# A change to a kernel

A Trainium2 kernel in raw Bass. Each change is traced through the code before it is run; then its result is given, and at the end why.

## The inputs

From the reference program:

~~~python
kernel_name = 'mk_cond_resid_d4_seqx_r4_b38c88'
~~~

The reference program's inputs, by name, type and shape:

~~~text
x: float32 [128, 64, 256]
cond_1024: float32 [128, 256]
itok_BxS_2_50255: int32 [128, 64]
L0_cond_W_z: float32 [256, 256]
L0_cond_U_z: float32 [256, 256]
L0_cond_C_z: float32 [256, 256]
L0_cond_b_z: float32 [256]
L0_cond_W_r: float32 [256, 256]
L0_cond_U_r: float32 [256, 256]
L0_cond_C_r: float32 [256, 256]
L0_cond_b_r: float32 [256]
L0_cond_W: float32 [256, 256]
L0_cond_U: float32 [256, 256]
L0_cond_C: float32 [256, 256]
L0_cond_b: float32 [256]
L1_cond_time_maa_k: float32 [256]
L1_cond_time_maa_r: float32 [256]
L1_cond_w_recept: float32 [256, 256]
L1_cond_w_key: float32 [16, 256, 512]
L1_cond_w_value: float32 [16, 512, 256]
L2_cond_W: float32 [256, 512]
L2_cond_b: float32 [256]
L2_cond_alpha: float32 [256]
L3_cond_Wx: float32 [256, 256]
L3_cond_Wh: float32 [256, 256]
L3_cond_b: float32 [256]
~~~

## The kernel

This version passes the check below. Parts that the changes do not touch are left out, as marked.

~~~python
import numpy as np
from contextlib import ExitStack
import concourse.bass as bass
import concourse.mybir as mybir
F32 = mybir.dt.float32
F32R = mybir.dt.float32r
I32 = mybir.dt.int32
ALU = mybir.AluOpType
ACT = mybir.ActivationFunctionType
AX = mybir.AxisListType
P = 128
B, T, D = 128, 64, 256
K = D // P
W = K * B
NP = T // 2
E, F = 16, 512
C = B * T // E
FT = F // P
ST = C // P
NSLOT = E * C
HASH = 5099 % E
NVEC = 8
V_BZ, V_BR, V_BH, V_MK, V_MR, V_B2, V_AL, V_B3 = range(NVEC)
C_R, C_Z, C_H = range(3)
U_R, U_Z, U_H, L2_H, L3_H = range(5)
S_R, S_Z, S_H, S_REC, S_L2, S_L3 = range(6)
HI, LO = 0, 1
AHEAD = 4
EARLY = 4
RA = 10
def wait_past(eng, sem, count):
    if not isinstance(count, int) or count > 0:
        eng.wait_ge(sem, count)
def exists(m, end=NP, start=0):
    return not isinstance(m, int) or start <= m < end
def build(nc, x, cond, ids, cmats, mats, smats, vecs, w_key, w_value, out, rows, yrows):
    with ExitStack() as ctx:
        scope = [ctx]
        def sb(name, shape, dt=F32):
            return scope[0].enter_context(nc.sbuf_tensor(name, shape, dt))
        def sem(name):
            return ctx.enter_context(nc.semaphore(name))
        bank = [ctx.enter_context(nc.psum_tensor(f"bank{i}", [P, 512], F32)) for i in range(8)]
        def pair_of(bk):
            return bk[:, :].rearrange("p (o s b) -> p o s b", o=K, s=2)
        xs = sb("xs", [P, (T + 1) * W])
        wm = sb("wm", [P, 5, K, D])
        wr = sb("wr", [P, 6, 2, K, D], F32R)
        vec = sb("vec", [P, NVEC, K])
        ident = sb("ident", [P, P])
        slot_i = sb("slot_i", [P, T], I32)
        idx = sb("idx", [P, 4], I32)
        rr = sb("rr", [P, EARLY, 2 * W])
        dx2 = [sb("dx2", [P, 2 * W])]
        xr = [sb("xr", [P, 2 * W])]
        xrs = [sb("xrs", [P, 2, 2, K, B], F32R)]
        phases = ctx.enter_context(ExitStack())
        scope[0] = phases
# ... lines 59 to 88 left out
            row = sb("row", [P, 4, D])
# ... lines 90 to 95 left out
            yo = sb("yo", [P, 2, ST, D])
# ... lines 97 to 103 left out
            yrow = sb("yrow", [P, 4, D])
            x2s = sb("x2s", [P, 2, 2, K, B], F32R)
            x3s = sb("x3s", [P, 2, 2, K, B], F32R)
            h2 = sb("h2", [P, 2, W])
            h3 = sb("h3", [P, 4, W])
            leak = sb("leak", [P, K])
            g2 = sb("g2", [P, W])
# ... lines 111 to 123 left out
        proj_mm = [sem(f"proj_mm_{g}") for g in "rzh"]
        cond_in = [sem(f"cond_in_{g}") for g in "rzh"]
        r_mm, z_mm, c_mm = sem("r_mm"), sem("z_mm"), sem("c_mm")
        r_sig, z_sig, c_tanh = sem("r_sig"), sem("z_sig"), sem("c_tanh")
        rh_ready, wh_ready, ph_ready = sem("rh_ready"), sem("wh_ready"), sem("ph_ready")
        x1_ready, dx_ready, xk_ready = sem("x1_ready"), sem("dx_ready"), sem("xk_ready")
        tr_mm, row_ready, idx_ready = sem("tr_mm"), sem("row_ready"), sem("idx_ready")
        scat = [sem(f"scat{i}") for i in range(4)]
        kv_in = [sem("kv_in0"), sem("kv_in1")]
        ein_in = [sem("ein_in0"), sem("ein_in1")]
        key_hi, value_hi, key_lo, value_lo = sem("key_hi"), sem("value_hi"), sem("key_lo"), sem("value_lo")
        einT_mm, ein_hi, ein_lo = sem("einT_mm"), sem("ein_hi"), sem("ein_lo")
        h_mm, rel_ready, sq_ready = sem("h_mm"), sem("rel_ready"), sem("sq_ready")
        hid_hi, hid_lo = sem("hid_hi"), sem("hid_lo")
        o_mm, o_ready = sem("o_mm"), sem("o_ready")
        y_out = [sem("y_out0"), sem("y_out1")]
        idy_ready = sem("idy_ready")
        gath = [sem(f"gath{i}") for i in range(4)]
        dx2_ready, xr_ready, xr_hi, xr_lo = sem("dx2_ready"), sem("xr_ready"), sem("xr_hi"), sem("xr_lo")
        rec_mm, rec_sig, yT_mm, ry_ready = sem("rec_mm"), sem("rec_sig"), sem("yT_mm"), sem("ry_ready")
        x2_ready, x2_hi, x2_lo = sem("x2_ready"), sem("x2_hi"), sem("x2_lo")
        x3_ready, x3_hi, x3_lo = sem("x3_ready"), sem("x3_hi"), sem("x3_lo")
        x2_used, x3_used = sem("x2_used"), sem("x3_used")
        h2_ready, h3_ready = sem("h2_ready"), sem("h3_ready")
        g_mm, g_sig, gz_ready, pre_ready = sem("g_mm"), sem("g_sig"), sem("gz_ready"), sem("pre_ready")
        p3_mm, out_ready, last_stored = sem("p3_mm"), sem("out_ready"), sem("last_stored")
        stored, summed = [sem("stored0"), sem("stored1")], [sem("summed0"), sem("summed1")]
        pool_paced = sem("pool_paced")
        FIRST = 4
        def loads_of(n):
            if isinstance(n, int) and n < FIRST:
                return 16
            return (n - (FIRST - 2)) * 16
        ZPARTS = 4
        ZR = NSLOT // ZPARTS
        def at(t):
            return bass.ds(t * W + W, W)
        def pair(n, before=0):
            return bass.ds(n * 2 * W + (1 - before) * W, 2 * W)
        def half(k):
            return slice(k * B, (k + 1) * B)
        def split_of(tile):
            return lambda c, k: tile[:, c, :, k, :]
        def parity(q):
            return (q + RA) % 2
        def rr_of(n):
            if isinstance(n, int) and n < EARLY:
                return rr[:, n, :]
            return rr_on[:, bass.ds((n - EARLY) * 2 * W, 2 * W)]
        def over_pairs(eng, pair_c):
            for n in range(-AHEAD, 4):
                pair_c(n, n % 2, n // 2, True)
            full = (NP - RA - 1) // 2
            with eng.Fori(2, full) as i:
                pair_c(2 * i, 0, i, True)
                pair_c(2 * i + 1, 1, i, True)
            for n in range(2 * full, 2 * full + 2):
                pair_c(n, n % 2, n // 2, True)
            with eng.Fori(full + 1, NP // 2 - 2) as i:
                pair_c(2 * i, 0, i, False)
                pair_c(2 * i + 1, 1, i, False)
            for n in range(NP - AHEAD, NP + 2):
                pair_c(n, n % 2, n // 2, True)
        block = ctx.enter_context(nc.Block())
        @block.sync
        def _(sp):
            sp.dma_start(xs[:, 0:W], cond).then_inc(c_in, 16)
            sp.dma_start(vec[:, :, :], vecs).then_inc(c_in, 16)
            sp.dma_start(xs[:, pair(0)], x[:, 0:2 * W]).then_inc(x0_in, 16)
            sp.dma_start(wsrc[:, 0:3, :, :], smats[:, 0:3, :, :]).then_inc(ws_in, 16)
            sp.dma_start(wm[:, U_R:U_H + 1, :, :], mats[:, U_R:U_H + 1, :, :]).then_inc(um_in, 16)
            sp.dma_start(xs[:, W + 2 * W:W + FIRST * 2 * W], x[:, 2 * W:FIRST * 2 * W]).then_inc(x_in, 16)
            sp.wait_ge(zeros_set, 1)
            for i in range(ZPARTS):
                sp.dma_start(rows[i * ZR:(i + 1) * ZR, :].rearrange("(p s) d -> p s d", p=P),
                             zeros[:, :].unsqueeze(1).broadcast_to([P, ZR // P, D])).then_inc(zfill, 16)
            sp.dma_start(yrows[NSLOT:NSLOT + 1, :], zeros[0:1, :]).then_inc(zfill, 16)
            with sp.Fori(FIRST, NP) as n:
                sp.wait_ge(x_in, loads_of(n) - 16)
                sp.dma_start(xs[:, pair(n)], x[:, bass.ds(n * 2 * W, 2 * W)]).then_inc(x_in, 16)
            sp.dma_start(wsrc[:, 3:6, :, :], smats[:, 3:6, :, :]).then_inc(wrest_in, 16)
            sp.dma_start(wm[:, L2_H:L3_H + 1, :, :], mats[:, L2_H:L3_H + 1, :, :]).then_inc(wrest_in, 16)
            def load_kv(e, u):
                sp.dma_start(wkv[:, u, 0, :], w_key[:, bass.ds(e * K * F, K * F)]).then_inc(kv_in[u], 16)
                sp.dma_start(wkv[:, u, 1, :], w_value[:, bass.ds(e * FT * D, FT * D)]).then_inc(kv_in[u], 16)
            def load_rows(e, u):
                sp.dma_start(ein[:, :, :],
                             rows[bass.ds(e * C, C), :].rearrange("(s p) d -> p s d", p=P)).then_inc(ein_in[u], 16)
            def store(e, u):
                sp.wait_ge(o_ready, (e + 1) * 2)
                sp.dma_start(yrows[bass.ds(e * C, C), :].rearrange("(s p) d -> p s d", p=P),
                             yo[:, u, :, :]).then_inc(y_out[u], 16)
            load_kv(0, 0)
            load_kv(1, 1)
            for u in range(4):
                sp.wait_ge(scat[u], 16 * (T // 4))
            load_rows(0, 0)
            sp.wait_ge(einT_mm, K)
            load_rows(1, 1)
            with sp.Fori(1, E // 2) as n:
                for u in range(2):
                    sp.wait_ge(key_lo, 2 * n + u - 1)
                    sp.wait_ge(value_lo, 2 * n + u - 1)
                    load_kv(2 * n + u, u)
                    sp.wait_ge(einT_mm, (2 * n + u) * K)
                    load_rows(2 * n + u, u)
                    store(2 * n + u - 2, u)
            for e in range(E - 2, E):
                store(e, e % 2)
            def store_x3(n, q, i):
                wait_past(sp, stored[q], i * 16)
                sp.wait_ge(x3_ready, 2 * n + 2)
                sp.dma_start(out[:, bass.ds(n * 2 * W, 2 * W)], xs[:, pair(n)]).then_inc(stored[q], 16)
            store_x3(0, 0, 0)
            store_x3(1, 1, 0)
# ... lines 239 to 242 left out
            sp.wait_ge(out_ready, 1)
            sp.dma_start(out[:, (NP - 1) * 2 * W:NP * 2 * W], xs[:, pair(NP - 1)]).then_inc(last_stored, 16)
            sp.wait_ge(summed[0], 16 * (NP // 2))
            sp.wait_ge(summed[1], 16 * (NP // 2 - 1))
            sp.wait_ge(stored[0], 16 * (NP // 2))
            sp.wait_ge(stored[1], 16 * (NP // 2 - 1))
            sp.wait_ge(last_stored, 16)
        @block.tensor
        def _(pe):
            gates = [bank[0:2], bank[2:4], bank[4:6]]
            MISC, TR = bank[6], bank[7]
            def prod32(dst, w, rhs, start=False, ready=None):
                for k in range(K):
                    if ready:
                        pe.wait_ge(ready[0], ready[1] + k + 1)
                    for o in range(K):
                        mm = pe.matmul(dst(o), w[:, k, o * P:(o + 1) * P], rhs(k),
                                       start=start and o == 0 and k == 0, stop=k == K - 1, skip_group_check=True)
                return mm
            def receptance(n, p, bk, banks):
                pe.wait_ge(xr_lo, n + 1)
                wait_past(pe, rec_sig, n + 1 - banks)
                prod_split(bk, S_REC, split_of(xrs[p])).then_inc(rec_mm, 1)
            def prod_split(bk, m, rhs, first=0, last=6 * K):
                passes = [(o, k, a, b) for o in range(K) for k in range(K) for a, b in ((HI, HI), (HI, LO), (LO, HI))]
                for o, k, a, b in passes[first:last]:
                    mm = pe.matmul(pair_of(bk)[:, o, :, :], wr[:, m, a, k, o * P:(o + 1) * P], rhs(b, k),
                                   start=(o, k, a, b) == (0, 0, HI, HI), stop=False, skip_group_check=True)
                return mm
            def step_of(bk, s):
                return lambda o: pair_of(bk)[:, o, s, :]
            def keep_warm(count, w, bk=5):
                for _ in range(count):
                    pe.matmul(bank[bk][:, 0:P], w[:, 0:P], w[:, 0:P], start=True, stop=True)
# ... lines 277 to 336 left out
            TT, HB, OB = bank[0:2], bank[2:4], bank[4:8]
            def turn_in(e, u, n):
                pe.wait_ge(ein_in[u], (n + 1) * 16)
                wait_past(pe, ein_lo, e * K)
                for k in range(K):
                    for s in range(ST):
                        mm = pe.transpose(TT[k][:, s * P:(s + 1) * P], ein[:, s, k * P:(k + 1) * P], ident[:, :])
                    mm.then_inc(einT_mm, 1)
            def hidden(e, u):
                pe.wait_ge(key_lo, e + 1)
                for f in range(FT):
                    wait_past(pe, rel_ready, e * FT + f - 1)
                    for k in range(K):
                        if f == 0:
                            pe.wait_ge(ein_lo, e * K + k + 1)
                        for a, b in ((HI, HI), (HI, LO), (LO, HI)):
                            mm = pe.matmul(HB[f % 2][:, :], wkr[:, u, a, k, f * P:(f + 1) * P], einr[:, b, k, :],
                                           start=k == 0 and (a, b) == (HI, HI), stop=k == K - 1 and a == LO)
                    mm.then_inc(h_mm, 1)
            def project(e, u):
                pe.wait_ge(value_lo, e + 1)
                wait_past(pe, o_ready, (e - 1) * 2)
                for f in range(FT):
                    pe.wait_ge(hid_lo, e * FT + f + 1)
                    for s in range(ST):
                        for a, b in ((HI, HI), (HI, LO), (LO, HI)):
                            mm = pe.matmul(OB[2 * u + s // 2][:, (s % 2) * D:(s % 2 + 1) * D],
                                           hidr[:, a, f, s * P:(s + 1) * P], wvr[:, u, b, f, :],
                                           start=f == 0 and s % 2 == 0 and (a, b) == (HI, HI),
                                           stop=f == FT - 1 and a == LO, skip_group_check=True)
                mm.then_inc(o_mm, 1)
            def experts(i, last=False):
                for u in range(2):
                    hidden(2 * i + u, u)
                    if not (last and u):
                        turn_in(2 * i + u + 1, 1 - u, i + u)
                    project(2 * i + u, u)
            for n in range(2, EARLY):
                receptance(n, 0, MISC, 1)
            turn_in(0, 0, 0)
            pe.wait_ge(rec_sig, EARLY)
            experts(0)
            with pe.Fori(1, E // 2 - 1) as i:
                experts(i)
            experts(E // 2 - 1, last=True)
            G, Q, REC, Y = bank[0:2], bank[2:4], bank[4:6], bank[6:8]
            def turn_y(n, q, s, count):
                if s == 0:
                    wait_past(pe, ry_ready, n - 1)
                pe.wait_ge(gath[2 * q + s], count * 16)
                for k in range(K):
                    mm = pe.transpose(Y[q][:, s * W + k * B:s * W + (k + 1) * B],
                                      yrow[:, 2 * q + s, k * P:(k + 1) * P], ident[:, :])
                mm.then_inc(yT_mm, 1)
            def proj2(n, q):
                pe.wait_ge(x2_lo, n + 1)
                prod_split(G[q], S_L2, split_of(x2s)).then_inc(x2_used, 1)
            def proj3(n, q):
                pe.wait_ge(x3_lo, n + 1)
                prod_split(Q[q], S_L3, split_of(x3s)).then_inc(x3_used, 1)
            def step3(t, q, s):
                pe.wait_ge(h3_ready, t + 1)
                prod32(step_of(Q[q], s), wm[:, L3_H, :, :], lambda k: h3[:, (2 * q + s - 1) % 4, half(k)])\
                    .then_inc(p3_mm, 1)
            def step2(t, q, s):
                prod32(step_of(G[q], s), wm[:, L2_H, :, :], lambda k: h2[:, 1 - s, half(k)],
                       ready=(h2_ready, 2 * t)).then_inc(g_mm, 1)
            def pair_c(n, q, i, ahead):
                if isinstance(n, int) and n in (-2, -1):
                    keep_warm(3, ident, 0)
                full = ahead and exists(n + RA)
                if exists(n):
                    step2(2 * n, q, 0)
                if exists(n + 1):
                    proj2(n + 1, 1 - q)
                if exists(n + 3):
                    turn_y(n + 3, 1 - q, 0, i + 2 + q)
                    if full:
                        turn_y(n + 3, 1 - q, 1, i + 2 + q)
                if exists(n - 2):
                    step3(2 * n - 3, q, 1)
                if exists(n):
                    step2(2 * n + 1, q, 1)
                if exists(n - 1):
                    proj3(n - 1, 1 - q)
                if exists(n + 3) and not full:
                    turn_y(n + 3, 1 - q, 1, i + 2 + q)
                if ahead and exists(n + RA, start=RA):
                    receptance(n + RA, parity(q), REC[parity(q)], 2)
                if exists(n - 1):
                    step3(2 * n - 2, 1 - q, 0)
            pe.wait_ge(o_ready, (E - 1) * 2)
            for n in range(EARLY, RA):
                receptance(n, n % 2, REC[n % 2], 2)
            pe.wait_ge(o_ready, E * 2)
            over_pairs(pe, pair_c)
        @block.scalar
        def _(act):
            def own_wait():
                act.wait_ge(zeros_set, 1)
            act.dma_start(id_i[:, :], ids).then_inc(id_in, 16)
            for m in (C_R, C_Z, C_H):
                act.dma_start(wc[:, m, :, :], cmats[:, m, :, :]).then_inc(cm_in[m], 16)
            act.wait_ge(zeros_set, 1)
            act.activation(warm[:, :], zeros[:, 0:1], ACT.Sigmoid).then_inc(warmed, 1)
            gates = [bank[0:2], bank[2:4], bank[4:6]]
            MISC, TR = bank[6], bank[7]
            def split_matrix(m):
                act.activation(wr[:, m, HI, :, :], wsrc[:, m, :, :], ACT.Copy).then_inc(ws_hi, 1)
            def split_x(n, q):
# ... lines 447 to 452 left out
                act.activation(xsp[:, q, HI, :, :, :].rearrange("p s k b -> p (s k b)"),
                               xs[:, pair(n)], ACT.Copy).then_inc(x_hi, 1)
            def row_out(t, u, sent):
                act.wait_ge(tr_mm, t + 1)
# ... lines 457 to 468 left out
            def high_xr(n, src, p, bufs):
                act.wait_ge(xr_ready, n + 1)
                wait_past(act, rec_mm, n + 1 - bufs)
                act.activation(xrs[p][:, HI, :, :, :].rearrange("p s k b -> p (s k b)"), xr[src][:, :], ACT.Copy)\
                   .then_inc(xr_hi, 1)
            def receptance(n, bk):
                own_wait()
                act.wait_ge(rec_mm, n + 1)
                act.activation(rr_of(n).rearrange("p (s k b) -> p k s b", s=2, k=K), pair_of(bk), ACT.Sigmoid)\
                   .then_inc(rec_sig, 1)
# ... lines 479 to 494 left out
            def pair_a(n, q, i):
                for s in range(2):
                    t = 2 * n + s
                    for g, (dst, f, mm, done) in enumerate(((rg, ACT.Sigmoid, r_mm, r_sig),
                                                            (zg, ACT.Sigmoid, z_mm, z_sig),
                                                            (hh, ACT.Tanh, c_mm, c_tanh))):
                        act.wait_ge(mm, t + 1)
                        act.activation(dst[:, :, :], pair_of(gates[g][q])[:, :, s, :], f).then_inc(done, 1)
                        if g == 1 and s == 0 and exists(n + 2):
                            split_x(n + 2, q)
                    if exists(t - 1, end=T):
                        row_out(t - 1, (2 * q + s - 1) % 4, i - 1 if q == s == 0 else i)
                    if isinstance(t, int):
                        spare(t)
# ... lines 509 to 535 left out
            TT, HB, OB = bank[0:2], bank[2:4], bank[4:8]
            def split_in(e):
                for k in range(K):
                    act.wait_ge(einT_mm, e * K + k + 1)
                    if k == 0:
                        wait_past(act, h_mm, e * FT)
                    act.activation(einr[:, HI, k, :], TT[k][:, :], ACT.Copy).then_inc(ein_hi, 1)
            def high_sq(e, f):
                act.wait_ge(sq_ready, e * FT + f + 1)
                act.activation(hidr[:, HI, f, :], hsq[:, f % 2, :], ACT.Copy).then_inc(hid_hi, 1)
            def expert(e, u, sent, ahead, last=False):
                if not last:
                    high_value(e + 1, 1 - u, sent + u)
                for f in range(FT):
                    act.wait_ge(h_mm, e * FT + f + 1)
                    wait_past(act, sq_ready, e * FT + f - 1)
                    act.activation(hrel[:, f % 2, :], HB[f % 2][:, :], ACT.Relu).then_inc(rel_ready, 1)
                    if f > 0:
                        high_sq(e, f - 1)
                high_sq(e, FT - 1)
                if not last:
                    split_in(e + 1)
                if isinstance(e, int) and e == 0:
                    high_xr(EARLY, 0, 0, 1)
                if ahead is not None:
                    high_key(e + 2, u, ahead)
                if last:
                    act.wait_ge(value_lo, E)
                    high_xr(EARLY + 1, 0, 1, 2)
                act.wait_ge(o_mm, e + 1)
                wait_past(act, y_out[u], sent * 16)
                for j in range(2):
                    act.activation(yo[:, u, 2 * j:2 * j + 2, :].rearrange("p s d -> p (s d)"),
                                   OB[2 * u + j][:, :], ACT.Copy).then_inc(o_ready, 1)
            split_in(0)
            expert(0, 0, 0, 1)
            expert(1, 1, 0, 1)
            with act.Fori(1, E // 2 - 1) as i:
                expert(2 * i, 0, i, i + 1)
                expert(2 * i + 1, 1, i, i + 1)
            expert(E - 2, 0, E // 2 - 1, None)
            expert(E - 1, 1, E // 2 - 1, None, last=True)
            G, Q, REC = bank[0:2], bank[2:4], bank[4:6]
            for n in range(EARLY, RA):
                receptance(n, REC[n % 2])
                if n + 2 < RA:
                    high_xr(n + 2, 1 - n % 2, n % 2, 2)
            def flat(t, c):
                return t[:, c, :, :, :].rearrange("p s k b -> p (s k b)")
            def high_x2(n):
                own_wait()
                act.wait_ge(x2_ready, n + 1)
                wait_past(act, x2_used, n)
                act.activation(flat(x2s, HI), xs[:, pair(n)], ACT.Copy).then_inc(x2_hi, 1)
            def high_x3(n):
                own_wait()
                act.wait_ge(x3_ready, 2 * n + 2)
                wait_past(act, x3_used, n)
                act.activation(flat(x3s, HI), xs[:, pair(n)], ACT.Copy).then_inc(x3_hi, 1)
            def gate2(t, q, s):
                act.wait_ge(g_mm, t + 1)
                for k in range(K):
                    act.activation(g2[:, half(k)], pair_of(G[q])[:, k, s, :], ACT.Sigmoid,
                                   bias=vec[:, V_B2, k:k + 1]).then_inc(g_sig, 1)
            def state2(t, s):
                for k in range(K):
                    act.wait_ge(pre_ready, 2 * t + k + 1)
                    act.activation(h2[:, s, half(k)], pre[:, half(k)], ACT.Tanh).then_inc(h2_ready, 1)
            def state3(t, q, s, i):
                wait_past(act, summed[q], i * 16)
# ... lines 606 to 609 left out
                a.then_inc(h3_ready, 1)
            def pair_c(n, q, i, ahead):
                if exists(n - 1):
                    high_x3(n - 1)
                if exists(n):
                    gate2(2 * n, q, 0)
                if exists(n - 2):
                    state3(2 * n - 4, q, 0, i - 1)
                if exists(n):
                    state2(2 * n, 0)
                if ahead and exists(n + RA, start=RA):
                    high_xr(n + RA, 1 - parity(q), parity(q), 2)
                if exists(n - 2):
                    state3(2 * n - 3, q, 1, i - 1)
                if exists(n):
                    gate2(2 * n + 1, q, 1)
                if exists(n + 2):
                    high_x2(n + 2)
                if exists(n):
                    state2(2 * n + 1, 1)
                if ahead and exists(n + RA, start=RA):
                    receptance(n + RA, REC[parity(q)])
            over_pairs(act, pair_c)
        @block.vector
        def _(dve):
            gates = [bank[0:2], bank[2:4], bank[4:6]]
            MISC = bank[6]
            dve.memset(zeros[:, :], 0.0).then_inc(zeros_set, 1)
            dve.memset(h[:, 0, :], 0.0).then_inc(h_ready, K)
# ... lines 639 to 676 left out
            def low(dst, src, high, done):
                dve.tensor_tensor(dst, src, high.bitcast(F32), ALU.subtract).then_inc(done, 1)
# ... lines 679 to 715 left out
            def mix_r(n, p, bufs):
                dve.wait_ge(dx2_ready, n + 1)
                wait_past(dve, xr_lo, n + 1 - bufs)
                xr3, dx3 = (v[p][:, :].rearrange("p (s k b) -> p s k b", s=2, k=K) for v in (xr, dx2))
                x3 = xs[:, pair(n)].rearrange("p (s k b) -> p s k b", s=2, k=K)
                for k in range(K):
                    a = dve.scalar_tensor_tensor(xr3[:, :, k, :], dx3[:, :, k, :], vec[:, V_MR, k:k + 1],
                                                 x3[:, :, k, :], ALU.mult, ALU.add)
                a.then_inc(xr_ready, 1)
            def deltas(n, p):
                dve.tensor_tensor(dx2[p][:, :], xs[:, pair(n, before=1)], xs[:, pair(n)], ALU.subtract)\
                   .then_inc(dx2_ready, 1)
            def low_xr(n, src, p):
                dve.wait_ge(xr_hi, n + 1)
                f = [xrs[p][:, c, :, :, :].rearrange("p s k b -> p (s k b)") for c in (HI, LO)]
                low(f[LO], xr[src][:, :], f[HI], xr_lo)
# ... lines 732 to 797 left out
            TT = bank[0:2]
# ... lines 799 to 805 left out
            def expert(e, u, key=True, last=False):
                if not last:
                    low_value(e + 1, 1 - u)
                for f in range(FT):
                    dve.wait_ge(rel_ready, e * FT + f + 1)
                    if f == 0:
                        wait_past(dve, o_mm, e)
                    wait_past(dve, hid_lo, e * FT + f - 1)
                    dve.tensor_tensor(hsq[:, f % 2, :], hrel[:, f % 2, :], hrel[:, f % 2, :], ALU.mult)\
                       .then_inc(sq_ready, 1)
                    if f > 0:
                        low_sq(e, f - 1)
                low_sq(e, FT - 1)
                if not last:
                    low_in(e + 1)
                if key and not last:
                    low_key(e + 2, u)
# ... lines 823 to 830 left out
                expert(2 * i + 1, 1)
            expert(E - 2, 0, key=False)
            expert(E - 1, 1, last=True)
            Y = bank[6:8]
            dve.wait_ge(key_lo, E)
            dve.wait_ge(value_lo, E)
            for n in range(EARLY + 1, RA):
                deltas(n + 1, n % 2)
                low_xr(n, (n + 1) % 2, n % 2)
                mix_r(n + 1, n % 2, 2)
            dve.wait_ge(y_out[0], 16 * (E // 2))
            dve.wait_ge(y_out[1], 16 * (E // 2))
            dve.tensor_scalar(leak[:, :], vec[:, V_AL, :], -1.0, 1.0, ALU.mult, ALU.add).then_inc(leak_ready, 1)
            dve.tensor_copy(h2[:, 1, :], xs[:, 0:W]).then_inc(h2_ready, K)
            dve.tensor_copy(h3[:, 3, :], xs[:, 0:W]).then_inc(h3_ready, 1)
            def flat(t, c):
                return t[:, c, :, :, :].rearrange("p s k b -> p (s k b)")
            def gate_y(n, q):
                dve.wait_ge(yT_mm, 2 * n + 2)
                dve.wait_ge(rec_sig, n + 1)
                dve.tensor_tensor(rr_of(n), Y[q][:, :], rr_of(n), ALU.mult).then_inc(ry_ready, 1)
            def low_x2(n):
                dve.wait_ge(x2_hi, n + 1)
                low(flat(x2s, LO), xs[:, pair(n)], flat(x2s, HI), x2_lo)
            def low_x3(n):
                dve.wait_ge(x3_hi, n + 1)
                low(flat(x3s, LO), xs[:, pair(n)], flat(x3s, HI), x3_lo)
            def add_y(n):
                dve.wait_ge(ry_ready, n + 1)
                dve.tensor_tensor(xs[:, pair(n)], xs[:, pair(n)], rr_of(n), ALU.add).then_inc(x2_ready, 1)
            def inner(t, s):
                for k in range(K):
                    dve.wait_ge(g_sig, 2 * t + k + 1)
                    dve.tensor_tensor(gz[:, half(k)], g2[:, half(k)], xs[:, bass.ds(t * W + W + k * B, B)], ALU.mult)\
                       .then_inc(gz_ready, 1)
                dve.wait_ge(h2_ready, 2 * t + 2)
                for k in range(K):
                    dve.wait_ge(gz_ready, 2 * t + k + 1)
                    dve.scalar_tensor_tensor(pre[:, half(k)], h2[:, 1 - s, half(k)], leak[:, k:k + 1], gz[:, half(k)],
                                             ALU.mult, ALU.add).then_inc(pre_ready, 1)
            def add_h2(t, s):
                dve.wait_ge(h2_ready, 2 * t + 4)
                dve.tensor_tensor(xs[:, at(t)], xs[:, at(t)], h2[:, s, :], ALU.add).then_inc(x3_ready, 1)
            def pair_c(n, q, i, ahead):
                if exists(n):
                    inner(2 * n, 0)
                if exists(n - 1):
                    low_x3(n - 1)
                if exists(n + 2):
                    gate_y(n + 2, q)
                if exists(n + 2):
                    add_y(n + 2)
                if exists(n):
                    add_h2(2 * n, 0)
                if ahead and exists(n + RA, start=RA):
                    low_xr(n + RA, 1 - parity(q), parity(q))
                if exists(n):
                    inner(2 * n + 1, 1)
                if exists(n + 2):
                    low_x2(n + 2)
                if exists(n):
                    add_h2(2 * n + 1, 1)
                if ahead and exists(n + RA + 1, start=RA + 1):
                    deltas(n + RA + 1, parity(q))
                if ahead and exists(n + RA + 1, start=RA + 1):
                    mix_r(n + RA + 1, parity(q), 2)
            over_pairs(dve, pair_c)
            n = NP - 1
            dve.wait_ge(h3_ready, T + 1)
            dve.tensor_tensor(xs[:, pair(n)], xs[:, pair(n)], h3[:, 2:4, :].rearrange("p s w -> p (s w)"),
                              ALU.add).then_inc(out_ready, 1)
        @block.gpsimd
        def _(pool):
            def own_wait():
                pool.wait_ge(zeros_set, 1)
            pool.iota(eidx[:, :, :], [[1, E], [0, T]], base=0, channel_multiplier=0,
                      allow_small_or_imprecise_dtypes=True).then_inc(consts, 1)
            pool.memset(carry[:, :], 1.0).then_inc(const_step, 1)
            pool.memset(lower[:, :], 1.0).then_inc(const_step, 1)
            pool.memset(ident[:, :], 0.0).then_inc(const_step, 1)
            pool.wait_ge(const_step, 3)
            carry3 = carry[:, :].rearrange("p (e t) -> p e t", t=T)
# ... lines 913 to 915 left out
                               base=0, channel_multiplier=-1).then_inc(consts, 1)
            pool.affine_select(ident[:, :], ident[:, :], pattern=[[-1, P]], compare_op=ALU.not_equal, fill=1.0,
                               base=0, channel_multiplier=1).then_inc(consts, 1)
            last_slot, zero_row = pool.to_reg(NSLOT - 1), pool.to_reg(NSLOT)
            def step_a(t, u):
                pool.wait_ge(h_ready, 2 * t + 4)
                pool.sem_inc(pool_paced, 1)
                pool.tensor_tensor(xs[:, at(t)], xs[:, at(t)], h[:, 1 - u, :], ALU.add).then_inc(x1_ready, 1)
                pool.wait_ge(x1_ready, t + 1)
                wait_past(pool, xk_ready, t - 1)
                pool.sem_inc(pool_paced, 1)
                pool.tensor_tensor(dx[:, u, :], xs[:, at(t - 1)], xs[:, at(t)], ALU.subtract).then_inc(dx_ready, 1)
            def scatter(t, u, sent):
                wait_past(pool, scat[u], sent * 16)
                pool.tensor_copy(idx[:, u:u + 1], slot_i[:, bass.ds(t, 1)]).then_inc(idx_ready, 1)
                pool.wait_ge(idx_ready, t + 1)
                pool.wait_ge(row_ready, t + 1)
                pool.sem_inc(pool_paced, 1)
                pool.indirect_dma_start(rows, bass.IndirectOffsetOnAxis(idx[:, u:u + 1], axis=0), row[:, u, :], None,
                                        bounds_check=last_slot, oob_is_err=False).then_inc(scat[u], 16)
            def deltas(n, p, bufs):
                wait_past(pool, xr_ready, n + 1 - bufs)
                own_wait()
                pool.tensor_tensor(dx2[p][:, :], xs[:, pair(n, before=1)], xs[:, pair(n)], ALU.subtract)\
                    .then_inc(dx2_ready, 1)
            def pair_a(n, q, i):
                for s in range(2):
                    t = 2 * n + s
                    if exists(t, end=T - 1):
                        step_a(t, s)
                    if isinstance(t, int) and t < 3:
                        continue
                    if isinstance(t, int) and t == 3:
                        pool.wait_ge(slots_ready, 1)
                        pool.wait_ge(zfill, 16 * (ZPARTS + 1))
                        scatter(0, 0, 0)
                        scatter(1, 1, 0)
                    scatter(t - 1, (2 * q + s - 1) % 4, i - 1 if q == s == 0 else i)
                    if isinstance(t, int) and t == T - 8:
                        deltas(0, 0, 1)
                    if isinstance(t, int) and t == T - 4:
                        deltas(1, 0, 1)
                    if isinstance(t, int) and t == T - 2:
                        deltas(2, 0, 1)
            for n in range(4):
                pair_a(n, n % 2, n // 2)
            with pool.Fori(2, NP // 2 - 2) as i:
                pair_a(2 * i, 0, i)
                pair_a(2 * i + 1, 1, i)
            for n in range(NP - 4, NP):
                pair_a(n, n % 2, n // 2)
            scatter(T - 1, 3, T // 4 - 1)
            for n in range(3, EARLY + 2):
                deltas(n, 0, 1)
            def gather(n, q, s, done):
                t, u = 2 * n + s, 2 * q + s
                wait_past(pool, gath[u], done * 16)
                wait_past(pool, yT_mm, t - 3)
                pool.tensor_copy(idx[:, u:u + 1], slot_i[:, bass.ds(t, 1)]).then_inc(idy_ready, 1)
                pool.wait_ge(idy_ready, t + 1)
                pool.sem_inc(pool_paced, 1)
                pool.indirect_dma_start(yrow[:, u, :], None, yrows, bass.IndirectOffsetOnAxis(idx[:, u:u + 1], axis=0),
                                        bounds_check=zero_row, oob_is_err=False).then_inc(gath[u], 16)
            def add_h3(n, q, i):
                pool.wait_ge(h3_ready, 2 * n + 3)
                pool.wait_ge(stored[q], (i + 1) * 16)
                wait_past(pool, summed[q], i * 16)
                pool.sem_inc(pool_paced, 1)
                pool.dma_start(out[:, bass.ds(n * 2 * W, 2 * W)],
                               h3[:, 2 * q:2 * q + 2, :].rearrange("p s w -> p (s w)"),
                               accum_op=ALU.add).then_inc(summed[q], 16)
            def pair_c(n, q, i, ahead):
                if exists(n + 4):
                    for s in range(2):
                        gather(n + 4, q, s, i + 2)
                if exists(n - 2, end=NP - 1):
                    add_h3(n - 2, q, i - 1)
            pool.wait_ge(value_lo, E)
            pool.wait_ge(key_lo, E)
            pool.wait_ge(y_out[0], 16 * (E // 2))
            pool.wait_ge(y_out[1], 16 * (E // 2))
            over_pairs(pool, pair_c)
def _halves(a):
    return a.reshape(K, P, -1).transpose(1, 0, 2)
def kernel(x, cond_1024, itok_BxS_2_50255, L0_cond_W_z, L0_cond_U_z, L0_cond_C_z, L0_cond_b_z, L0_cond_W_r,
           L0_cond_U_r, L0_cond_C_r, L0_cond_b_r, L0_cond_W, L0_cond_U, L0_cond_C, L0_cond_b,
           L1_cond_time_maa_k, L1_cond_time_maa_r, L1_cond_w_recept, L1_cond_w_key, L1_cond_w_value,
           L2_cond_W, L2_cond_b, L2_cond_alpha, L3_cond_Wx, L3_cond_Wh, L3_cond_b):
# ... lines 1004 to 1009 left out
    smats = [L0_cond_W_r, L0_cond_W_z, L0_cond_W, a(L1_cond_w_recept).T, l2[D:], L3_cond_Wx]
# ... lines 1011 to 1025 left out
    args = [nc.dram_tensor(n, v.shape, mybir.dt.from_np(v.dtype), kind="ExternalInput").ap() for n, v in laid.items()]
    out = nc.dram_tensor("out", (P, T * W), F32, kind="ExternalOutput").ap()
    rows = nc.dram_tensor("rows", (NSLOT, D), F32, kind="Internal").ap()
    yrows = nc.dram_tensor("yrows", (NSLOT + 1, D), F32, kind="Internal").ap()
# ... lines 1030 to 1034 left out
~~~

## The check

Each version is built for the chip and then run in the instruction-level simulator with its race detector on. The run must end, and the outputs must be finite and agree with the reference within bounds. A version can fail by a data race, a semaphore race, a deadlock, NaN or inf, wrong values, a read of memory that it has not written, or a refusal by the build. The simulator fills memory that was never written with NaN and refuses most reads of bytes that still belong to an earlier tile. The race detector takes semaphore waits and drains, with what follows from them, as order. Queue order serves between TensorE's matmuls and transposes, except in the row-tile case below; on another engine it does not order a compute instruction's write after an earlier compute instruction's read, whatever the distance. It also counts as data races, when nothing orders them, two engines on one PSUM bank and 32-partition quadrant, reads included; two matmuls from different row tiles of one tiling mode into one bank and quadrant; and two Pool instructions in which different Q7 cores both read or both write the same 16 partitions, the cores being counted from each operand's start partition. A wait on an engine's compute instruction covers its earlier compute instructions. Most reads of SBUF or PSUM bytes last written under another tensor's name are refused, padding included.

## Change 1, to the kernel above

~~~diff
--- before.py
+++ after.py
@@ -27,7 +27,7 @@
 HI, LO = 0, 1
 AHEAD = 4
 EARLY = 4
-RA = 10
+RA = 9
 def wait_past(eng, sem, count):
     if not isinstance(count, int) or count > 0:
         eng.wait_ge(sem, count)
@@ -49,7 +49,6 @@
         vec = sb("vec", [P, NVEC, K])
         ident = sb("ident", [P, P])
         slot_i = sb("slot_i", [P, T], I32)
-        idx = sb("idx", [P, 4], I32)
         rr = sb("rr", [P, EARLY, 2 * W])
         dx2 = [sb("dx2", [P, 2 * W])]
         xr = [sb("xr", [P, 2 * W])]
@@ -127,7 +126,7 @@
         r_sig, z_sig, c_tanh = sem("r_sig"), sem("z_sig"), sem("c_tanh")
         rh_ready, wh_ready, ph_ready = sem("rh_ready"), sem("wh_ready"), sem("ph_ready")
         x1_ready, dx_ready, xk_ready = sem("x1_ready"), sem("dx_ready"), sem("xk_ready")
-        tr_mm, row_ready, idx_ready = sem("tr_mm"), sem("row_ready"), sem("idx_ready")
+        tr_mm, row_ready = sem("tr_mm"), sem("row_ready")
         scat = [sem(f"scat{i}") for i in range(4)]
         kv_in = [sem("kv_in0"), sem("kv_in1")]
         ein_in = [sem("ein_in0"), sem("ein_in1")]
@@ -137,7 +136,8 @@
         hid_hi, hid_lo = sem("hid_hi"), sem("hid_lo")
         o_mm, o_ready = sem("o_mm"), sem("o_ready")
         y_out = [sem("y_out0"), sem("y_out1")]
-        idy_ready = sem("idy_ready")
+        o_half, y_half, wz_in = sem("o_half"), sem("y_half"), sem("wz_in")
+        ry_first, x2_first = sem("ry_first"), sem("x2_first")
         gath = [sem(f"gath{i}") for i in range(4)]
         dx2_ready, xr_ready, xr_hi, xr_lo = sem("dx2_ready"), sem("xr_ready"), sem("xr_hi"), sem("xr_lo")
         rec_mm, rec_sig, yT_mm, ry_ready = sem("rec_mm"), sem("rec_sig"), sem("yT_mm"), sem("ry_ready")
@@ -148,7 +148,6 @@
         g_mm, g_sig, gz_ready, pre_ready = sem("g_mm"), sem("g_sig"), sem("gz_ready"), sem("pre_ready")
         p3_mm, out_ready, last_stored = sem("p3_mm"), sem("out_ready"), sem("last_stored")
         stored, summed = [sem("stored0"), sem("stored1")], [sem("summed0"), sem("summed1")]
-        pool_paced = sem("pool_paced")
         FIRST = 4
         def loads_of(n):
             if isinstance(n, int) and n < FIRST:
@@ -164,14 +163,15 @@
             return slice(k * B, (k + 1) * B)
         def split_of(tile):
             return lambda c, k: tile[:, c, :, k, :]
+        wz = wm[:, U_Z, :, :]
         def parity(q):
             return (q + RA) % 2
         def rr_of(n):
             if isinstance(n, int) and n < EARLY:
                 return rr[:, n, :]
             return rr_on[:, bass.ds((n - EARLY) * 2 * W, 2 * W)]
-        def over_pairs(eng, pair_c):
-            for n in range(-AHEAD, 4):
+        def over_pairs(eng, pair_c, first=1):
+            for n in range(first, 4):
                 pair_c(n, n % 2, n // 2, True)
             full = (NP - RA - 1) // 2
             with eng.Fori(2, full) as i:
@@ -218,6 +218,7 @@
             for u in range(4):
                 sp.wait_ge(scat[u], 16 * (T // 4))
             load_rows(0, 0)
+            sp.dma_start(wz, smats[:, S_L2, :, :]).then_inc(wz_in, 16)
             sp.wait_ge(einT_mm, K)
             load_rows(1, 1)
             with sp.Fori(1, E // 2) as n:
@@ -228,8 +229,11 @@
                     sp.wait_ge(einT_mm, (2 * n + u) * K)
                     load_rows(2 * n + u, u)
                     store(2 * n + u - 2, u)
-            for e in range(E - 2, E):
-                store(e, e % 2)
+            store(E - 2, 0)
+            for j, landed in enumerate((y_half, y_out[1])):
+                sp.wait_ge(o_ready, E * 2 - 1 + j)
+                sp.dma_start(yrows[(2 * E - 2 + j) * C // 2:(2 * E - 1 + j) * C // 2, :].rearrange("(s p) d -> p s d", p=P),
+                             yo[:, 1, 2 * j:2 * j + 2, :]).then_inc(landed, 16)
             def store_x3(n, q, i):
                 wait_past(sp, stored[q], i * 16)
                 sp.wait_ge(x3_ready, 2 * n + 2)
@@ -353,7 +357,7 @@
                             mm = pe.matmul(HB[f % 2][:, :], wkr[:, u, a, k, f * P:(f + 1) * P], einr[:, b, k, :],
                                            start=k == 0 and (a, b) == (HI, HI), stop=k == K - 1 and a == LO)
                     mm.then_inc(h_mm, 1)
-            def project(e, u):
+            def project(e, u, last=False):
                 pe.wait_ge(value_lo, e + 1)
                 wait_past(pe, o_ready, (e - 1) * 2)
                 for f in range(FT):
@@ -364,13 +368,15 @@
                                            hidr[:, a, f, s * P:(s + 1) * P], wvr[:, u, b, f, :],
                                            start=f == 0 and s % 2 == 0 and (a, b) == (HI, HI),
                                            stop=f == FT - 1 and a == LO, skip_group_check=True)
+                        if last and f == FT - 1 and s == 1:
+                            mm.then_inc(o_half, 1)
                 mm.then_inc(o_mm, 1)
             def experts(i, last=False):
                 for u in range(2):
                     hidden(2 * i + u, u)
                     if not (last and u):
                         turn_in(2 * i + u + 1, 1 - u, i + u)
-                    project(2 * i + u, u)
+                    project(2 * i + u, u, last and u)
             for n in range(2, EARLY):
                 receptance(n, 0, MISC, 1)
             turn_in(0, 0, 0)
@@ -389,7 +395,7 @@
                                       yrow[:, 2 * q + s, k * P:(k + 1) * P], ident[:, :])
                 mm.then_inc(yT_mm, 1)
             def proj2(n, q):
-                pe.wait_ge(x2_lo, n + 1)
+                pe.wait_ge(x2_lo, n)
                 prod_split(G[q], S_L2, split_of(x2s)).then_inc(x2_used, 1)
             def proj3(n, q):
                 pe.wait_ge(x3_lo, n + 1)
@@ -401,9 +407,30 @@
             def step2(t, q, s):
                 prod32(step_of(G[q], s), wm[:, L2_H, :, :], lambda k: h2[:, 1 - s, half(k)],
                        ready=(h2_ready, 2 * t)).then_inc(g_mm, 1)
+            def single2(s):
+                pe.wait_ge((x2_first, x2_ready)[s], 1)
+                return prod32(step_of(G[0], s), wz, lambda k: xs[:, s * W + W + k * B:s * W + W + (k + 1) * B],
+                              start=s == 0)
+            def first_pair():
+                receptance(EARLY + 2, 0, REC[0], 2)
+                pe.wait_ge(o_ready, E * 2)
+                turn_y(0, 0, 0, 1)
+                receptance(EARLY + 3, 1, REC[1], 2)
+                pe.wait_ge(wz_in, 16)
+                single2(0)
+                step2(0, 0, 0)
+                turn_y(0, 0, 1, 1)
+                single2(1).then_inc(x2_used, 1)
+                for s in range(2):
+                    turn_y(1, 1, s, 1)
+                receptance(EARLY + 4, 0, REC[0], 2)
+                step2(1, 0, 1)
+                proj2(1, 1)
+                for n in (2, 3):
+                    for s in range(2):
+                        turn_y(n, n % 2, s, 2)
+                receptance(RA, 1, REC[1], 2)
             def pair_c(n, q, i, ahead):
-                if isinstance(n, int) and n in (-2, -1):
-                    keep_warm(3, ident, 0)
                 full = ahead and exists(n + RA)
                 if exists(n):
                     step2(2 * n, q, 0)
@@ -426,9 +453,9 @@
                 if exists(n - 1):
                     step3(2 * n - 2, 1 - q, 0)
             pe.wait_ge(o_ready, (E - 1) * 2)
-            for n in range(EARLY, RA):
+            for n in range(EARLY, EARLY + 2):
                 receptance(n, n % 2, REC[n % 2], 2)
-            pe.wait_ge(o_ready, E * 2)
+            first_pair()
             over_pairs(pe, pair_c)
         @block.scalar
         def _(act):
@@ -562,9 +589,14 @@
                 if last:
                     act.wait_ge(value_lo, E)
                     high_xr(EARLY + 1, 0, 1, 2)
-                act.wait_ge(o_mm, e + 1)
+                if last:
+                    act.wait_ge(o_half, 1)
+                else:
+                    act.wait_ge(o_mm, e + 1)
                 wait_past(act, y_out[u], sent * 16)
                 for j in range(2):
+                    if last and j == 1:
+                        act.wait_ge(o_mm, E)
                     act.activation(yo[:, u, 2 * j:2 * j + 2, :].rearrange("p s d -> p (s d)"),
                                    OB[2 * u + j][:, :], ACT.Copy).then_inc(o_ready, 1)
             split_in(0)
@@ -576,7 +608,7 @@
             expert(E - 2, 0, E // 2 - 1, None)
             expert(E - 1, 1, E // 2 - 1, None, last=True)
             G, Q, REC = bank[0:2], bank[2:4], bank[4:6]
-            for n in range(EARLY, RA):
+            for n in range(EARLY, EARLY + 4):
                 receptance(n, REC[n % 2])
                 if n + 2 < RA:
                     high_xr(n + 2, 1 - n % 2, n % 2, 2)
@@ -629,6 +661,15 @@
                     state2(2 * n + 1, 1)
                 if ahead and exists(n + RA, start=RA):
                     receptance(n + RA, REC[parity(q)])
+            gate2(0, 0, 0)
+            state2(0, 0)
+            receptance(EARLY + 4, REC[0])
+            high_x2(1)
+            high_xr(RA, 0, 1, 2)
+            gate2(1, 0, 1)
+            state2(1, 1)
+            high_x2(2)
+            receptance(RA, REC[1])
             over_pairs(act, pair_c)
         @block.vector
         def _(dve):
@@ -834,11 +875,12 @@
             Y = bank[6:8]
             dve.wait_ge(key_lo, E)
             dve.wait_ge(value_lo, E)
-            for n in range(EARLY + 1, RA):
+            for n in range(EARLY + 1, EARLY + 3):
                 deltas(n + 1, n % 2)
                 low_xr(n, (n + 1) % 2, n % 2)
                 mix_r(n + 1, n % 2, 2)
             dve.wait_ge(y_out[0], 16 * (E // 2))
+            dve.wait_ge(y_half, 16)
             dve.wait_ge(y_out[1], 16 * (E // 2))
             dve.tensor_scalar(leak[:, :], vec[:, V_AL, :], -1.0, 1.0, ALU.mult, ALU.add).then_inc(leak_ready, 1)
             dve.tensor_copy(h2[:, 1, :], xs[:, 0:W]).then_inc(h2_ready, K)
@@ -850,7 +892,7 @@
                 dve.wait_ge(rec_sig, n + 1)
                 dve.tensor_tensor(rr_of(n), Y[q][:, :], rr_of(n), ALU.mult).then_inc(ry_ready, 1)
             def low_x2(n):
-                dve.wait_ge(x2_hi, n + 1)
+                dve.wait_ge(x2_hi, n)
                 low(flat(x2s, LO), xs[:, pair(n)], flat(x2s, HI), x2_lo)
             def low_x3(n):
                 dve.wait_ge(x3_hi, n + 1)
@@ -894,6 +936,38 @@
                     deltas(n + RA + 1, parity(q))
                 if ahead and exists(n + RA + 1, start=RA + 1):
                     mix_r(n + RA + 1, parity(q), 2)
+            def first_y(s):
+                part = slice(s * W, (s + 1) * W)
+                dve.wait_ge(yT_mm, s + 1)
+                dve.wait_ge(rec_sig, 1)
+                dve.tensor_tensor(rr_of(0)[:, part], Y[0][:, part], rr_of(0)[:, part], ALU.mult)\
+                    .then_inc((ry_first, ry_ready)[s], 1)
+                dve.wait_ge((ry_first, ry_ready)[s], 1)
+                dve.tensor_tensor(xs[:, at(s)], xs[:, at(s)], rr_of(0)[:, part], ALU.add)\
+                    .then_inc((x2_first, x2_ready)[s], 1)
+            def ahead_xr(n):
+                deltas(n + 1, n % 2)
+                mix_r(n + 1, n % 2, 2)
+            n = EARLY + 3
+            deltas(n + 1, n % 2)
+            low_xr(n, (n + 1) % 2, n % 2)
+            mix_r(n + 1, n % 2, 2)
+            for s in range(2):
+                first_y(s)
+            low_xr(EARLY + 4, 1, 0)
+            ahead_xr(RA - 1)
+            inner(0, 0)
+            gate_y(1, 1)
+            add_y(1)
+            add_h2(0, 0)
+            low_x2(1)
+            inner(1, 1)
+            gate_y(2, 0)
+            add_y(2)
+            add_h2(1, 1)
+            low_xr(RA, 0, 1)
+            low_x2(2)
+            ahead_xr(RA)
             over_pairs(dve, pair_c)
             n = NP - 1
             dve.wait_ge(h3_ready, T + 1)
@@ -919,19 +993,14 @@
             last_slot, zero_row = pool.to_reg(NSLOT - 1), pool.to_reg(NSLOT)
             def step_a(t, u):
                 pool.wait_ge(h_ready, 2 * t + 4)
-                pool.sem_inc(pool_paced, 1)
                 pool.tensor_tensor(xs[:, at(t)], xs[:, at(t)], h[:, 1 - u, :], ALU.add).then_inc(x1_ready, 1)
                 pool.wait_ge(x1_ready, t + 1)
                 wait_past(pool, xk_ready, t - 1)
-                pool.sem_inc(pool_paced, 1)
                 pool.tensor_tensor(dx[:, u, :], xs[:, at(t - 1)], xs[:, at(t)], ALU.subtract).then_inc(dx_ready, 1)
             def scatter(t, u, sent):
                 wait_past(pool, scat[u], sent * 16)
-                pool.tensor_copy(idx[:, u:u + 1], slot_i[:, bass.ds(t, 1)]).then_inc(idx_ready, 1)
-                pool.wait_ge(idx_ready, t + 1)
                 pool.wait_ge(row_ready, t + 1)
-                pool.sem_inc(pool_paced, 1)
-                pool.indirect_dma_start(rows, bass.IndirectOffsetOnAxis(idx[:, u:u + 1], axis=0), row[:, u, :], None,
+                pool.indirect_dma_start(rows, bass.IndirectOffsetOnAxis(slot_i[:, t:t + 1], axis=0), row[:, u, :], None,
                                         bounds_check=last_slot, oob_is_err=False).then_inc(scat[u], 16)
             def deltas(n, p, bufs):
                 wait_past(pool, xr_ready, n + 1 - bufs)
@@ -957,12 +1026,7 @@
                         deltas(1, 0, 1)
                     if isinstance(t, int) and t == T - 2:
                         deltas(2, 0, 1)
-            for n in range(4):
-                pair_a(n, n % 2, n // 2)
-            with pool.Fori(2, NP // 2 - 2) as i:
-                pair_a(2 * i, 0, i)
-                pair_a(2 * i + 1, 1, i)
-            for n in range(NP - 4, NP):
+            for n in range(NP):
                 pair_a(n, n % 2, n // 2)
             scatter(T - 1, 3, T // 4 - 1)
             for n in range(3, EARLY + 2):
@@ -971,20 +1035,17 @@
                 t, u = 2 * n + s, 2 * q + s
                 wait_past(pool, gath[u], done * 16)
                 wait_past(pool, yT_mm, t - 3)
-                pool.tensor_copy(idx[:, u:u + 1], slot_i[:, bass.ds(t, 1)]).then_inc(idy_ready, 1)
-                pool.wait_ge(idy_ready, t + 1)
-                pool.sem_inc(pool_paced, 1)
-                pool.indirect_dma_start(yrow[:, u, :], None, yrows, bass.IndirectOffsetOnAxis(idx[:, u:u + 1], axis=0),
+                pool.indirect_dma_start(yrow[:, u, :], None, yrows,
+                                        bass.IndirectOffsetOnAxis(slot_i[:, t:t + 1], axis=0),
                                         bounds_check=zero_row, oob_is_err=False).then_inc(gath[u], 16)
             def add_h3(n, q, i):
                 pool.wait_ge(h3_ready, 2 * n + 3)
                 pool.wait_ge(stored[q], (i + 1) * 16)
                 wait_past(pool, summed[q], i * 16)
-                pool.sem_inc(pool_paced, 1)
                 pool.dma_start(out[:, bass.ds(n * 2 * W, 2 * W)],
                                h3[:, 2 * q:2 * q + 2, :].rearrange("p s w -> p (s w)"),
                                accum_op=ALU.add).then_inc(summed[q], 16)
-            def pair_c(n, q, i, ahead):
+            def pair_c(n, q, i):
                 if exists(n + 4):
                     for s in range(2):
                         gather(n + 4, q, s, i + 2)
@@ -993,8 +1054,10 @@
             pool.wait_ge(value_lo, E)
             pool.wait_ge(key_lo, E)
             pool.wait_ge(y_out[0], 16 * (E // 2))
+            pool.wait_ge(y_half, 16)
             pool.wait_ge(y_out[1], 16 * (E // 2))
-            over_pairs(pool, pair_c)
+            for n in range(-AHEAD, NP + 2):
+                pair_c(n, n % 2, n // 2)
 def _halves(a):
     return a.reshape(K, P, -1).transpose(1, 0, 2)
 def kernel(x, cond_1024, itok_BxS_2_50255, L0_cond_W_z, L0_cond_U_z, L0_cond_C_z, L0_cond_b_z, L0_cond_W_r,
~~~

### Trace

1. The diff, in order:
- `RA` 10→9; this flips `parity(q)` to 1−q and changes the trips of `over_pairs`.
- `idx`, `idx_ready`, `idy_ready` and `pool_paced` go; the indirect DMAs index `slot_i[:, t:t + 1]` directly.
- New semaphores `o_half, y_half, wz_in, ry_first, x2_first`; new view `wz` of `wm[:, U_Z]`.
- `over_pairs` starts at n=1.
- SP loads `wz` and stores the last expert's output in two halves.
- PE: `project` signals `o_half`; `proj2` counts one lower; `single2` and `first_pair` are added, using banks 0, 1 and 4 to 7; the `keep_warm` call in `pair_c` goes.
- ACT: the last expert copies in halves, the receptance loop is shorter, and there is an explicit prologue.
- DVE: shorter loop, `y_half` wait, `low_x2` one lower, `first_y`, `ahead_xr`, explicit prologue.
- Pool: paced increments removed, loops fully unrolled, `y_half` wait.

2. RA=9 in the loops. `full = (32 - 9 - 1) // 2` = 11. The ranges are n=1..3, Fori 4..21, n=22 and 23, Fori 24..27 (ahead False), then 28..33. `receptance(n + RA)` reaches 30 at n=21 and 31 at n=22; n=23 fails `exists`. DVE's `deltas(n + RA + 1)` reaches 31 at n=21, and n=22 gives 32 and is skipped. Each pair from 10 to 31 is served once, pairs 4 to 9 by the prologues. The counts close.

3. Do the `slot_i` operands need a constant t? Pool's pairs are now all Python ints, in `for n in range(NP)` and `for n in range(-AHEAD, NP + 2)`, so `t:t + 1` is a plain slice. `pool.wait_ge(slots_ready, 1)` stands before the first scatter. The writer of `slot_i` is in left-out lines (`route`/`place`), so nothing further is claimed. The removed `idx` waits protected only the removed copies.

4. `wz`: F32 `[P, K, D]`, loaded from `smats[:, S_L2]` after all `scat` waits, hence after phase A's rows have been produced. The reader waits `wz_in >= 16`. The matmul's lhsT slice is `[P, 128]` and its moving operand `[P, 128]`, both in SBUF. Legal.

5. Last expert's halves. The PE signal at f=3, s=1 marks bank 6's end; ACT waits `o_half` and copies bank 6 while PE writes bank 7 for s=2,3. TensorE matmuls complete in program order, so bank 6 is finished. The f loop is outermost, and f=3 is its last visit to s=0,1. SP stores the halves after `o_ready` 31 and 32, and Pool and DVE wait for both `y_half` and `y_out[1]`. The `y_out[1]` total remains 8 increments of 16, since its last one is the second half. It holds.

6. Semaphore renumbering for x2. `single2(1)` gives `x2_used` 1, and `proj2(1)` gives 2. `high_x2(1)` needs `x2_ready` 2 and `x2_used` 1, and gives `x2_hi` 1. `low_x2(1)` waits 1, and `proj2(1)` waits `x2_lo` 1. A middle pair, n=16, waits `x2_ready` 17, and 16 in each other place. Consistent.

7. Does the prologue hang? PE: receptance 4, 5, 6; `turn_y(0)` s=0; receptance 7; `single2(0)`, which waits `x2_first` from DVE's `first_y(0)`. DVE reaches that after `low_xr(7)` and `mix_r(8)`, which need `xr_hi` 8 from ACT's `high_xr(7)` after receptance 5. ACT's `high_xr(8)` follows receptance 6. `state2(0, 0)` needs `inner(0, 0)`, which needs `gate2(0)`, which needs `g_mm` 1. `gate_y(1)` needs `yT_mm` 4, issued before PE's receptance 8. `gate_y(2)` needs `yT_mm` 6, issued after `proj2(1)`, whose `x2_lo` 1 DVE gives earlier. No cycle appears.

8. Bank 6, `Y[0]`: `first_y(0)` reads its first half while PE has yet to transpose s=1 into it. Can they meet? PE's `turn_y(0, 0, 1, 1)` comes after `single2(0)`, which waits `x2_first`; that comes after the DVE read through `ry_first`. The second DVE read waits `yT_mm` 2, and the next PE write, `turn_y(2)`, waits `ry_ready` 1. Closed by the `x2_first` wait.

9. Bank 0, `G[0]`. Layout `"p (o s b)"` with K=2, s=2, b=128 fills 512 columns, one bank, so both steps s=0 and s=1 lie in bank 0 over all 128 partitions. Accumulation: `single2(0)` starts once at o=0, k=0; the other columns find clear bits and overwrite, and `single2(1)` without start does likewise. The arithmetic is right.

10. Who else touches bank 0 at that time? PE issues `step2(0, 0, 0)` with `.then_inc(g_mm, 1)`. ACT's `gate2(0, 0, 0)` waits `g_mm >= 1` and runs two activations reading `pair_of(G[0])[:, k, 0, :]`. PE goes on to `turn_y(0, 0, 1, 1)` (waits `gath[1]`) and then `single2(1)`, whose only wait is `x2_ready >= 1`, writing columns of s=1 in bank 0. Is `single2(1)` ordered after the ACT reads?

11. `x2_ready` 1 comes from DVE's `first_y(1)`. Its waits are `yT_mm` 2, `rec_sig` 1 and `ry_ready` 1. Earlier DVE waits (`xr_hi` 8, `xr_lo`) lead to ACT work before `gate2`. The first DVE wait on `g_sig` is in `inner(0, 0)`, which follows `first_y(1)`, `low_xr(8)` and `ahead_xr(8)`. `gath[1]` comes from Pool, which waits on nothing of `gate2` for pair 0. PE itself has no wait on `g_sig`. So no chain leads from ACT's reads to PE's write.

12. In the ordinary path the second step writes only in `step2(2n+1)`, which waits `h2_ready` 2t+k+1, hence `state2`, hence both `gate2` activations; and the x2 product for both steps is written before s=0's gate. The new `single2(1)` falls between without that wait. The Trainium skill's PSUM page says disjoint columns of one bank and quadrant still collide between a TensorE write and a ScalarE read. The check counts it as a data race.

13. Remaining: `proj2(1, 1)` writes bank 1, free since the experts. `proj2(2, 0)` into bank 0 follows `step2(2)`, which waits `h2_ready` 5 and 6 from `state2(1)`, after `gate2(1)`. Fine.

14. Weighing: no build fault, hang or wrong count was found in the printed lines. The one fault is the missing order between ACT's `gate2(0, 0, 0)` reads and PE's `single2(1)` writes in bank 0. It exists on every run as an absence of ordering, early in phase C. The forecast is a data race reported as a PSUM bank conflict.

Verdict before the run: it fails with a data race (chance of passing: 6 in 100).

### Result

The version failed with a data race.

~~~text
PsumBankConflict: PSUM bank conflict (core 0): PE WRITE(bank0) and the earlier Activation READ(bank0) both use PSUM bank 0, partitions 0-31, and nothing orders them: the earlier instruction is Activation instruction #548 and engine PE is only synchronized with Activation instructions through #543.
Prior Instruction I-3212 : ACT Activation out=[dt.float32@g2_set+128:[[256, 128], [1, 128]]] in=[dt.float32@bank0_set+256:[[512, 128], [1, 128]], dt.float32@vec_set+11:[[16, 128], [1, 1]], 1, 0] func=ActivationFunctionType.Sigmoid  update:S[g_sig]++1
Current Instruction I-1604 :  PE Matmult wait:S[x2_ready]>=1 out=[dt.float32@bank0_set+128:[[512, 128], [1, 128]]] in=[dt.float32@xs_set+512:[[16640, 128], [1, 128]], dt.float32@wm_set+512:[[2560, 128], [1, 128]]] start_tensor_calc=False stop_tensor_calc=False tile_size=(128, 128) tile_position=(0, 0) 
~~~

## Trying a fix

Steps 10 to 12 found this fault. The ACT read at `bank0_set+256` with bias `vec_set+11` is `gate2(0, 0, 0)` for k=1. The PE write at `bank0_set+128`, reading `xs_set+512`, is the first matmul of `single2(1)`; `x2_ready` 1 does not cover that read.

~~~diff
--- before.py
+++ after.py
@@ -421,4 +421,5 @@
                 step2(0, 0, 0)
                 turn_y(0, 0, 1, 1)
+                pe.wait_ge(g_sig, K)
                 single2(1).then_inc(x2_used, 1)
                 for s in range(2):
~~~

`g_sig` reaches K=2 only after both gate activations have read bank 0. They need `g_mm` 1 from the earlier `step2(0, 0, 0)`, and ACT's preceding `high_xr(8)` and `receptance(7)` need PE and DVE work already issued, so no cycle forms. No count changes. Later writes to banks 0 and 1 and the receptance banks recount as ordered. What remains is a hidden fault, perhaps in left-out lines or in the unrolled Pool code. Chance of passing: 87 in 100.

The patched version passed the check.

The run confirms that waiting `g_sig` for K=2 closes the order and that no deadlock or hidden fault shows under the check; it proves no other hunk alone, and the patched version was not run on a chip. The patch cures the fault and adds one wait. It gives up the overlap of `single2(1)`, and of the PE work behind it, with `gate2(0, 0, 0)`. Issuing `turn_y(0, 0, 1, 1)` and `single2(1)` before `step2(0, 0, 0)` would be another place to mend it.

## Why change 1 failed

The deciding rule is from the check and the Trainium skill's PSUM page: a TensorE write and a ScalarE read of one bank and quadrant need an order, disjoint columns included. Before the change, the pair's x2 product was issued whole before its first gate. The page reports `PSUM_COLLISION` for such a pair, so a run on a chip could end with that error and wrong data read if the two overlap in time; this was not run.

The trace in hindsight. The forecast before the change's run was right. Steps 10 and 11 decided it: `single2(1)` waits only for `x2_ready`, and no chain leads to it from ACT's gate reads.

Step 12 holds for every matmul of the second step: `step2` waits `ready[1] + k + 1`, so its k=0 matmuls wait only for h2 half 0, but ACT issues both `gate2` activations before `state2`, and a wait covers earlier ones.

Step 3 left the writer of `slot_i` to left-out lines. The patched version passes with the other hunks unchanged, so under the check neither that operand nor the counts and waits of steps 2 to 8 brought a further failure.

To carry over. When an accumulation that was issued whole before a PSUM bank's first reader is split so that part of it comes later, check that the later matmul and that reader are ordered one before the other, directly or through other waits, wherever they share a 32-partition quadrant of the bank, even where the columns are disjoint.
